# A change to a kernel

A Trainium2 kernel in Tile for eight cores. Each change is traced through the code before it is run; then its result is given, and at the end why.

## The inputs

From the reference program:

~~~python
kernel_name = 'mk_audio_tower_d1_tok_audfeat1024_r4_4cb25a'
~~~

The reference program's inputs, by name, type and shape, before any split over the cores:

~~~text
x: bfloat16 [32, 375, 256]
L0_tok_Wv: bfloat16 [256, 256]
L0_tok_bv: bfloat16 [256]
L0_tok_Wo: bfloat16 [256, 256]
L0_tok_bo: bfloat16 [256]
L0_tok_decay_w: bfloat16 [32]
L0_attn_wq: bfloat16 [256, 256]
L0_attn_bq: bfloat16 [256]
L0_attn_wk: bfloat16 [256, 256]
L0_attn_bk: bfloat16 [256]
L0_attn_wv: bfloat16 [256, 256]
L0_attn_bv: bfloat16 [256]
L0_attn_wo: bfloat16 [256, 256]
L0_attn_bo: bfloat16 [256]
L0_ffn_router_w: bfloat16 [256, 16]
L0_ffn_wg_r: bfloat16 [16, 256, 64]
L0_ffn_wu_r: bfloat16 [16, 256, 64]
L0_ffn_wd_r: bfloat16 [16, 64, 256]
L0_ffn_wg_s: bfloat16 [2, 256, 128]
L0_ffn_wu_s: bfloat16 [2, 256, 128]
L0_ffn_wd_s: bfloat16 [2, 128, 256]
~~~

## The kernel

This version passes the check below.

~~~python
import concourse.bass as bass
import concourse.tile as tile
from concourse import mybir
F32 = mybir.dt.float32
BF = mybir.dt.bfloat16
HF = mybir.dt.float16
ALU = mybir.AluOpType
ACTF = mybir.ActivationFunctionType
NS = 4
T = 376
TP = 384
D = 256
NH = 16
def input_shard_spec():
    return {"x": (("core_a", "core_b", "hbm"), None, None)}
def kernel(tc, ins, outs):
    nc = tc.nc
    out = outs[0]
    x = ins["x"]
    def col2(ap):
        return ap.rearrange("(k p) -> p k", p=128)
    wz_d = nc.dram_tensor("wz_scratch", [1, 288], BF)
    comb_d = [nc.dram_tensor(f"comb_scratch{s}", [16, TP], BF) for s in range(NS)]
    with (
        tc.sbuf_pool(name="const", bufs=1) as cp,
        tc.sbuf_pool(name="seq", bufs=1) as sp,
        tc.sbuf_pool(name="work", bufs=2) as wp,
        tc.psum_pool(name="psc", bufs=2) as psc,
        tc.psum_pool(name="pgu", bufs=3) as pgu,
        tc.psum_pool(name="ppv", bufs=1) as ppv,
        tc.psum_pool(name="pmm", bufs=2) as pmm,
    ):
        ident = cp.tile([128, 128], BF, name="ident")
        nc.gpsimd.memset(ident[:], 0.0)
        nc.gpsimd.affine_select(out=ident[:], in_=ident[:], compare_op=ALU.not_equal, fill=1.0, base=0,
                                pattern=[[-1, 128]], channel_multiplier=1)
        identh = cp.tile([128, 128], HF, name="identh")
        nc.vector.tensor_copy(identh[:], ident[:])
        zrow = cp.tile([1, 288], BF, name="zrow")
        nc.vector.memset(zrow[:], 0.0)
        nc.sync.dma_start(out=wz_d[:, 127:159], in_=ins["L0_tok_decay_w"][:].rearrange("(o n) -> o n", o=1))
        nc.sync.dma_start(out=wz_d[:, 0:127], in_=zrow[0:1, 0:127])
        nc.sync.dma_start(out=wz_d[:, 159:288], in_=zrow[0:1, 159:288])
        xs = []
        for s in range(NS):
            xt = sp.tile([128, 3, D], BF, name=f"x{s}")
            xs.append(xt)
        def load_x(s, eng):
            eng.dma_start(out=xs[s][:, 0:2, :], in_=x[s, 0:256, :].rearrange("(c p) d -> p c d", p=128))
            eng.dma_start(out=xs[s][0:119, 2, :], in_=x[s, 256:375, :])
        def wload(name, src, shape, eng):
            t = cp.tile(shape, BF, name=name)
            eng.dma_start(out=t[:], in_=src)
            return t
        kp = "(k p) n -> p k n"
        wo_t = wload("wot", ins["L0_tok_Wo"][:, :].rearrange(kp, p=128), [128, 2, D], nc.scalar)
        wv_t = wload("wvt", ins["L0_tok_Wv"][:, :].rearrange(kp, p=128), [128, 2, D], nc.scalar)
        load_x(0, nc.sync)
        wbc = cp.tile([128, 32], BF, name="wbc")
        nc.gpsimd.dma_start(out=wbc[:], in_=ins["L0_tok_decay_w"][:].rearrange("(o n) -> o n", o=1).broadcast_to([128, 32]))
        hk = cp.tile([128, 160], BF, name="hk")
        nc.sync.dma_start(out=hk[:], in_=bass.AP(wz_d, 0, [[1, 128], [1, 160]]))
        def cload(name, src):
            t = cp.tile([128, 2], BF, name=name)
            nc.gpsimd.dma_start(out=t[:], in_=col2(src), allow_slow_non_contiguous=True)
            return t
        bv_t = cload("bvt", ins["L0_tok_bv"][:])
        bo_t = cp.tile([128, D], BF, name="bot")
        nc.gpsimd.dma_start(out=bo_t[:], in_=ins["L0_tok_bo"][:].rearrange("(o n) -> o n", o=1).broadcast_to([128, D]))
        wq = wload("wq", ins["L0_attn_wq"][:, :].rearrange(kp, p=128), [128, 2, D], nc.sync)
        wk = wload("wk", ins["L0_attn_wk"][:, :].rearrange(kp, p=128), [128, 2, D], nc.sync)
        wv = wload("wv", ins["L0_attn_wv"][:, :].rearrange(kp, p=128), [128, 2, D], nc.sync)
        bq = cload("bq", ins["L0_attn_bq"][:])
        bk = cload("bk", ins["L0_attn_bk"][:])
        bva = cload("bva", ins["L0_attn_bv"][:])
        bo_a = cp.tile([128, D], BF, name="boa")
        nc.gpsimd.dma_start(out=bo_a[:], in_=ins["L0_attn_bo"][:].rearrange("(o n) -> o n", o=1).broadcast_to([128, D]))
        load_x(1, nc.sync)
        wo = wload("wo", ins["L0_attn_wo"][:, :].rearrange(kp, p=128), [128, 2, D], nc.sync)
        rw = wload("rw", ins["L0_ffn_router_w"][:, :].rearrange(kp, p=128), [128, 2, 16], nc.sync)
        load_x(2, nc.sync)
        load_x(3, nc.sync)
        wg = cp.tile([128, 2, 1280], BF, name="wg")
        wu = cp.tile([128, 2, 1280], BF, name="wu")
        wd = cp.tile([128, 10, D], BF, name="wd")
        for t, r, sh in ((wg, "L0_ffn_wg_r", "L0_ffn_wg_s"), (wu, "L0_ffn_wu_r", "L0_ffn_wu_s")):
            for k in range(2):
                nc.sync.dma_start(
                    out=t[:, k, 1024:1280].rearrange("p (n m) -> p n m", m=128),
                    in_=ins[sh][:, 128 * k:128 * (k + 1), :].rearrange("n p m -> p n m"))
                nc.sync.dma_start(
                    out=t[:, k, 0:1024].rearrange("p (e m) -> p e m", m=64),
                    in_=ins[r][:, 128 * k:128 * (k + 1), :].rearrange("e p m -> p e m"))
        nc.sync.dma_start(out=wd[:, 0:8, :], in_=ins["L0_ffn_wd_r"][:, :, :].rearrange("e m d -> (e m) d").rearrange("(c p) d -> p c d", p=128))
        nc.sync.dma_start(out=wd[:, 8:10, :], in_=ins["L0_ffn_wd_s"][:, :, :].rearrange("n p d -> p n d"))
        sel = cp.tile([16, 1024], BF, name="sel")
        nc.gpsimd.tensor_copy(sel[:].rearrange("p (e m) -> p e m", m=64), ident[0:16, 0:16].unsqueeze(2).broadcast_to([16, 16, 64]))
        mhalf = cp.tile([128, 3], F32, name="mhalf")
        nc.gpsimd.memset(mhalf[:], -0.5)
        band = cp.tile([128, 160], BF, name="band")
        nc.vector.tensor_copy(band[:], hk[:, ::-1])
        sumw = cp.tile([128, 1], F32, name="sumw")
        nc.vector.tensor_reduce(out=sumw[:], in_=wbc[:], axis=mybir.AxisListType.X, op=ALU.add)
        woT = cp.tile([128, 2, D], BF, name="woT")
        for jk in range(2):
            pt = pmm.tile([128, 512], F32, tag="mm", name="ps")
            ptb = pt[:].bitcast(BF)
            for ok in range(2):
                nc.tensor.transpose(ptb[:, 128 * ok:128 * ok + 128], wo_t[:, ok, 128 * jk:128 * jk + 128], ident[:])
            nc.vector.tensor_copy(woT[:, jk, :], ptb[:, 0:256])
        wc = cp.tile([128, 2, D], HF, name="wc")
        for ik in range(2):
            pt = pmm.tile([128, 512], F32, tag="mm", name="ps")
            for jk in range(2):
                nc.tensor.matmul(pt[:, 0:256], lhsT=wv_t[:, jk, 128 * ik:128 * ik + 128], rhs=woT[:, jk, :],
                                 start=(jk == 0), stop=(jk == 1))
            nc.vector.tensor_copy(wc[:, ik, :], pt[:, 0:256])
        bc = cp.tile([128, D], F32, name="bc")
        pt = pmm.tile([128, 512], F32, tag="mm", name="ps")
        for jk in range(2):
            nc.tensor.matmul(pt[:, 0:256], lhsT=bv_t[:, jk:jk + 1].broadcast_to([128, 128]), rhs=woT[:, jk, :],
                             start=(jk == 0), stop=(jk == 1))
        nc.vector.scalar_tensor_tensor(out=bc[:], in0=pt[:, 0:256], scalar=sumw[:], in1=bo_t[:], op0=ALU.mult, op1=ALU.add)
        boe = cp.tile([128, D], F32, name="boe")
        def make_boe():
            pt = pmm.tile([128, 512], F32, tag="mm", name="ps")
            for jk in range(2):
                nc.tensor.matmul(pt[:, 0:256], lhsT=bva[:, jk:jk + 1].broadcast_to([128, 128]), rhs=wo[:, jk, :],
                                 start=(jk == 0), stop=(jk == 1))
            nc.vector.tensor_tensor(out=boe[:], in0=pt[:, 0:256], in1=bo_a[:], op=ALU.add)
        bqf = cp.tile([128, 2], F32, name="bqf")
        bkf = cp.tile([128, 2], F32, name="bkf")
        nc.vector.tensor_copy(bqf[:], bq[:])
        nc.vector.tensor_copy(bkf[:], bk[:])
        mask8 = cp.tile([128, 8], F32, name="mask8")
        nc.gpsimd.memset(mask8[:], 1.0)
        nc.gpsimd.affine_select(out=mask8[:], in_=mask8[:], compare_op=ALU.is_ge, fill=0.0, base=0,
                                pattern=[[-16, 8]], channel_multiplier=1)
        nc.gpsimd.affine_select(out=mask8[:], in_=mask8[:], compare_op=ALU.is_ge, fill=0.0, base=15,
                                pattern=[[16, 8]], channel_multiplier=-1)
        kpad_all = sp.tile([128, NS, NH, TP], HF, name="kpad")
        vaug_all = sp.tile([128, NS, 3, NH, 17], HF, name="vaug")
        qT_all = sp.tile([128, NS, 2, TP], HF, name="qT")
        h_all = sp.tile([128, NS, 3, D], F32, name="h")
        kpads = [kpad_all[:, i] for i in range(NS)]
        vaugs = [vaug_all[:, i] for i in range(NS)]
        for i in range(NS):
            nc.gpsimd.memset(vaugs[i][:, :, :, 16:17], 1.0)
            if i:
                (nc.vector if i == 1 else nc.gpsimd).memset(kpads[i].bitcast(mybir.dt.uint32), 0)
        bounds = cp.tile([1, NS], F32, name="bounds")
        flag = cp.tile([1, 1], mybir.dt.int32, name="flag")
        st = [dict() for _ in range(NS)]
        def layernorm(src, dst, tagp):
            stats = wp.tile([128, 3, 6], F32, tag=tagp + "st", name="stats")
            mv = wp.tile([128, 3, 2], F32, tag=tagp + "mv", name="mv")
            rstd = wp.tile([128, 3], F32, tag=tagp + "rs", name="rstd")
            for m in range(3):
                nc.vector.bn_stats(out=stats[:, m, :], in_=src[:, m, :])
                nc.vector.bn_aggr(out=mv[:, m, :], in_=stats[:, m, :])
            nc.gpsimd.tensor_scalar(out=rstd[:], in0=mv[:, :, 1], scalar1=1e-5, scalar2=None, op0=ALU.add)
            nc.gpsimd.tensor_tensor(out=rstd[:], in0=rstd[:], in1=mhalf[:], op=ALU.pow)
            for m in range(3):
                nc.vector.tensor_scalar(out=dst[:, m, :], in0=src[:, m, :], scalar1=mv[:, m, 0:1],
                                        scalar2=rstd[:, m:m + 1], op0=ALU.subtract, op1=ALU.mult)
        def transpose_tiles(src, dst):
            pt = pmm.tile([128, 512], F32, tag="mm", name="ps")
            ptb = pt[:].bitcast(HF)[:, 0:2 * TP].rearrange("p (k t) -> p k t", k=2)
            for k in range(2):
                for m in range(3):
                    nc.tensor.transpose(ptb[:, k, 128 * m:128 * m + 128], src[:, m, 128 * k:128 * k + 128], identh[:])
            nc.scalar.copy(out=dst[:], in_=ptb)
        def add_boe(s):
            h = st[s]["h"]
            nc.gpsimd.tensor_tensor(out=h, in0=h, in1=boe[:].unsqueeze(1).broadcast_to([128, 3, D]), op=ALU.add)
        def phase_a(s):
            xt = xs[s]
            sT = wp.tile([128, 2, TP], HF, tag="sT", name="sT")
            for dk in range(2):
                pt = pgu.tile([128, 512], F32, tag="gu", name="ps")
                for m in range(3):
                    kk = 128 if m < 2 else 119
                    nc.tensor.matmul(pt[:, 128 * m:128 * m + 128], lhsT=xt[0:kk, m, 128 * dk:128 * dk + 128],
                                     rhs=band[0:kk, 0:128], start=True, stop=(m == 0))
                    if m:
                        nc.tensor.matmul(pt[:, 128 * m:128 * m + 32], lhsT=xt[:, m - 1, 128 * dk:128 * dk + 128],
                                         rhs=band[:, 128:160], start=False, stop=True)
                nc.scalar.copy(out=sT[:, dk, :], in_=pt[:, 0:TP])
            yield
            h = h_all[:, s]
            st[s]["h"] = h
            for m in range(3):
                pt = pmm.tile([128, 512], F32, tag="mm", name="ps")
                for dk in range(2):
                    nc.tensor.matmul(pt[:, 0:256], lhsT=sT[:, dk, 128 * m:128 * m + 128], rhs=wc[:, dk, :],
                                     start=(dk == 0), stop=(dk == 1))
                nc.vector.tensor_tensor(out=h[:, m, :], in0=pt[:, 0:256], in1=bc[:], op=ALU.add)
            xn = wp.tile([128, 3, D], HF, tag="xn", name="xn", bufs=3)
            yield
            layernorm(h, xn, "a")
            yield
            xnT = wp.tile([128, 2, TP], HF, tag="xT", name="xnT", bufs=3)
            transpose_tiles(xn, xnT)
            yield
            qT = qT_all[:, s]
            kT = wp.tile([128, 2, TP], HF, tag="kT", name="kT")
            kpad = kpads[s]
            for w_, b_, o_ in ((wk, bkf, kT), (wq, bqf, qT)):
                for hh in range(2):
                    pt = pgu.tile([128, 512], F32, tag="gu", name="ps")
                    for k in range(2):
                        nc.tensor.matmul(pt[:, 0:TP], lhsT=w_[:, k, 128 * hh:128 * hh + 128], rhs=xnT[:, k, :],
                                         start=(k == 0), stop=(k == 1))
                    if w_ is wq:
                        nc.scalar.activation(out=o_[:, hh, :], in_=pt[:, 0:TP], func=ACTF.Identity, bias=b_[:, hh:hh + 1])
                    else:
                        nc.vector.tensor_scalar(out=o_[:, hh, :], in0=pt[:, 0:TP], scalar1=b_[:, hh:hh + 1], scalar2=None, op0=ALU.add)
                    if w_ is wk:
                        for j in range(8):
                            if s == 0:
                                nc.vector.tensor_scalar(out=kpad[:, hh * 8 + j, :], in0=kT[:, hh, :], scalar1=mask8[:, j:j + 1],
                                                        scalar2=None, op0=ALU.mult)
                            else:
                                nc.sync.dma_start(out=kpad[16 * j:16 * j + 16, hh * 8 + j, :], in_=kT[16 * j:16 * j + 16, hh, :])
                    yield
            va = vaugs[s]
            for m in range(3):
                pt = pmm.tile([128, 512], F32, tag="mm", name="ps")
                for k in range(2):
                    nc.tensor.matmul(pt[:, 0:256], lhsT=xnT[:, k, 128 * m:128 * m + 128], rhs=wv[:, k, :],
                                     start=(k == 0), stop=(k == 1))
                nc.scalar.copy(out=va[:, m, :, 0:16], in_=pt[:, 0:256].rearrange("p (h e) -> p h e", e=16))
                yield
            qa = wp.tile([128, 2], F32, tag="qa", name="qa")
            ka = wp.tile([128, 2], F32, tag="ka", name="ka")
            AX = mybir.AxisListType.X
            nc.vector.tensor_reduce(out=qa[:], in_=qT, axis=AX, op=ALU.max, apply_absolute_value=True)
            nc.vector.tensor_reduce(out=ka[:], in_=kT[:], axis=AX, op=ALU.max, apply_absolute_value=True)
            nc.vector.tensor_tensor(out=qa[:], in0=qa[:], in1=ka[:], op=ALU.mult)
            pb = pmm.tile([128, 512], F32, tag="mm", name="ps")
            for hh in range(2):
                nc.tensor.matmul(pb[0:1, 8 * hh:8 * hh + 8], lhsT=qa[:, hh:hh + 1], rhs=mask8[:], start=True, stop=True)
            nc.vector.tensor_reduce(out=bounds[0:1, s:s + 1], in_=pb[0:1, 0:16], axis=AX, op=ALU.max)
            st[s].update(qT=qT, kpad=kpad, va=va)
            if s:
                add_boe(s)
            yield
        BLK = {(0, 0): 0, (0, 1): 1, (0, 2): 2, (1, 1): 3, (1, 2): 4, (2, 2): 5}
        def pv_stage(P, g, va, attn):
            pv = ppv.tile([128, 512], F32, tag="pv", name="pv")
            pvv = pv[:, 0:3 * 68].rearrange("p (m j e) -> p m j e", m=3, e=17)
            for j in range(4):
                for m in range(3):
                    for c in range(m + 1):
                        kk = 128 if c < 2 else 120
                        b = BLK[(c, m)]
                        nc.tensor.matmul(pvv[:, m, j, :], lhsT=P[0:kk, j, 128 * b:128 * b + 128],
                                         rhs=va[0:kk, c, 4 * g + j, :], start=(c == 0), stop=(c == m))
            rc = wp.tile([128, 3, 4], F32, tag="rc", name="rc")
            nc.vector.reciprocal(out=rc[:], in_=pvv[:, :, :, 16])
            nc.vector.tensor_tensor(out=attn[:, :, 64 * g:64 * g + 64].rearrange("p m (j e) -> p m j e", e=16),
                                    in0=pvv[:, :, :, 0:16], in1=rc[:].unsqueeze(3).broadcast_to([128, 3, 4, 16]), op=ALU.mult)
        def attention(s):
            qT, kpad, va = st[s]["qT"], st[s]["kpad"], st[s]["va"]
            attn = wp.tile([128, 3, D], HF, tag="attn", name="attn", bufs=2)
            st[s]["attn"] = attn
            for g in range(4):
                P = wp.tile([128, 4, 768], BF, tag="P", name="P", bufs=3)
                st[s]["P"] = P
                for j in range(4):
                    hd = 4 * g + j
                    hh = hd // 8
                    p0 = psc.tile([128, 512], F32, tag="sc", name="psc")
                    nc.tensor.matmul(p0[:, 0:384], lhsT=kpad[:, hd, 0:128], rhs=qT[:, hh, :], start=True, stop=True)
                    nc.scalar.activation(out=P[:, j, 0:384], in_=p0[:, 0:384], func=ACTF.Exp, scale=0.25)
                    p1 = psc.tile([128, 512], F32, tag="sc", name="psc")
                    nc.tensor.matmul(p1[:, 0:256], lhsT=kpad[:, hd, 128:256], rhs=qT[:, hh, 128:384], start=True, stop=True)
                    nc.tensor.matmul(p1[:, 256:384], lhsT=kpad[:, hd, 256:384], rhs=qT[:, hh, 256:384], start=True, stop=True)
                    nc.scalar.activation(out=P[:, j, 384:768], in_=p1[:, 0:384], func=ACTF.Exp, scale=0.25)
                    yield
                for b in (0, 3, 5):
                    blk = P[:, :, 128 * b:128 * b + 128]
                    nc.gpsimd.affine_select(out=blk, in_=blk, compare_op=ALU.is_ge, fill=0.0, base=0,
                                            pattern=[[0, 4], [1, 128]], channel_multiplier=-1)
                pv_stage(P, g, va, attn)
                yield
        def true_max_attention(s):
            one = bass.ds(s, 1)
            qT, kpad, va, h = (t[:, one].squeeze(1) for t in (qT_all, kpad_all, vaug_all, h_all))
            attn = wp.tile([128, 3, D], HF, tag="slow_at", name="attn", bufs=1)
            with tc.For_i(0, 2, 1) as hh, tc.For_i(0, 8, 1) as j:
                hd = hh * 8 + j
                P = wp.tile([128, 4, 768], BF, tag="P", name="P", bufs=3)
                for m in range(3):
                    n = 128 * (m + 1)
                    ps = pmm.tile([128, 512], F32, tag="mm", name="ps")
                    nc.tensor.matmul(ps[:, 0:n], lhsT=qT[:, bass.ds(hh, 1), 128 * m:128 * m + 128].squeeze(1),
                                     rhs=kpad[:, bass.ds(hd, 1), 0:n].squeeze(1), start=True, stop=True)
                    sc = wp.tile([128, TP], F32, tag="slow_sc", name="sc", bufs=1)
                    nc.vector.tensor_scalar(out=sc[:, 0:n], in0=ps[:, 0:n], scalar1=0.25, scalar2=None, op0=ALU.mult)
                    dg = sc[:, 128 * m:128 * m + 128]
                    nc.gpsimd.affine_select(out=dg, in_=dg, compare_op=ALU.is_ge, fill=-1e30, base=0,
                                            pattern=[[-1, 128]], channel_multiplier=1)
                    nm = wp.tile([128, 1], F32, tag="slow_nm", name="nm", bufs=1)
                    nc.vector.tensor_reduce(out=nm[:], in_=sc[:, 0:n], axis=mybir.AxisListType.X, op=ALU.max, negate=True)
                    Pq = wp.tile([128, TP], BF, tag="slow_p", name="Pq", bufs=1)
                    nc.scalar.activation(out=Pq[:, 0:n], in_=sc[:, 0:n], func=ACTF.Exp, bias=nm[:])
                    pt = pmm.tile([128, 512], F32, tag="mm", name="ps")
                    ptb = pt[:].bitcast(BF)
                    for c in range(m + 1):
                        nc.tensor.transpose(ptb[:, 128 * c:128 * c + 128], Pq[:, 128 * c:128 * c + 128], ident[:])
                    nc.vector.tensor_copy(P[:, m, 0:n], ptb[:, 0:n])
                pv = ppv.tile([128, 512], F32, tag="pv", name="pv")
                for m in range(3):
                    for c in range(m + 1):
                        kk = 128 if c < 2 else 120
                        nc.tensor.matmul(pv[:, 17 * m:17 * m + 17], lhsT=P[0:kk, m, 128 * c:128 * c + 128],
                                         rhs=va[0:kk, c, bass.ds(hd, 1), :].squeeze(1), start=(c == 0), stop=(c == m))
                pvv = pv[:, 0:51].rearrange("p (m e) -> p m e", e=17)
                rc = wp.tile([128, 3, 4], F32, tag="rc", name="rc")
                nc.vector.reciprocal(out=rc[:, :, 0], in_=pvv[:, :, 16])
                nc.vector.tensor_tensor(out=attn[:].rearrange("p m (h e) -> p m h e", e=16)[:, :, bass.ds(hd, 1), :].squeeze(2),
                                        in0=pvv[:, :, 0:16], in1=rc[:, :, 0:1].broadcast_to([128, 3, 16]), op=ALU.mult)
            aT = wp.tile([128, 2, TP], HF, tag="xT", name="aT", bufs=3)
            transpose_tiles(attn, aT)
            for m in range(3):
                pt = pmm.tile([128, 512], F32, tag="mm", name="ps")
                for k in range(2):
                    nc.tensor.matmul(pt[:, 0:256], lhsT=aT[:, k, 128 * m:128 * m + 128], rhs=wo[:, k, :],
                                     start=(k == 0), stop=(k == 1))
                nc.vector.tensor_tensor(out=h[:, m, :], in0=pt[:, 0:256], in1=h[:, m, :], op=ALU.add)
        def guard(started):
            bm = wp.tile([1, 1], F32, tag="bm", name="bm")
            nc.vector.tensor_reduce(out=bm[:], in_=bounds[:], axis=mybir.AxisListType.X, op=ALU.max)
            nc.vector.tensor_scalar(out=flag[:], in0=bm[:], scalar1=240.0, scalar2=None, op0=ALU.is_gt)
            fl = nc.values_load(flag[0:1, 0:1], min_val=0, max_val=1)
            with tc.If(fl > 0):
                with tc.For_i(0, NS, 1) as s:
                    true_max_attention(s)
                for s in range(NS):
                    nc.vector.memset(st[s]["va"][:, :, :, 0:16], 0.0)
                    nc.vector.memset(st[s]["qT"], 0.0)
                    if s in started:
                        nc.vector.memset(st[s]["attn"][:], 0.0)
                nc.vector.memset(st[started[-1]]["P"][:], 1.0)
        def post_a(s):
            attn, h = st[s]["attn"], st[s]["h"]
            aT = wp.tile([128, 2, TP], HF, tag="xT", name="aT", bufs=3)
            transpose_tiles(attn, aT)
            h2 = h
            for m in range(3):
                pt = pmm.tile([128, 512], F32, tag="mm", name="ps")
                for k in range(2):
                    nc.tensor.matmul(pt[:, 0:256], lhsT=aT[:, k, 128 * m:128 * m + 128], rhs=wo[:, k, :],
                                     start=(k == 0), stop=(k == 1))
                nc.vector.tensor_tensor(out=h2[:, m, :], in0=pt[:, 0:256], in1=h[:, m, :], op=ALU.add)
                yield
            xn = wp.tile([128, 3, D], HF, tag="xn", name="xn2", bufs=3)
            layernorm(h2, xn, "b")
            yield
            xT = wp.tile([128, 2, TP], HF, tag="xT", name="x2T", bufs=3)
            transpose_tiles(xn, xT)
            yield
            pr = pmm.tile([128, 512], F32, tag="mm", name="ps")
            for m in range(3):
                for k in range(2):
                    nc.tensor.matmul(pr[:, 16 * m:16 * m + 16], lhsT=xT[:, k, 128 * m:128 * m + 128], rhs=rw[:, k, :],
                                     start=(k == 0), stop=(k == 1))
            lg = wp.tile([128, 3, 16], F32, tag="lg", name="lg")
            nc.vector.tensor_copy(lg[:], pr[:, 0:48].rearrange("p (m e) -> p m e", e=16))
            yield
            mx = wp.tile([128, 3, 8], F32, tag="mx", name="mx")
            for m in range(3):
                nc.vector.max(out=mx[:, m, :], in_=lg[:, m, :])
            ex = wp.tile([128, 3, 16], F32, tag="ex", name="ex")
            nc.vector.tensor_tensor(out=ex[:], in0=lg[:], in1=mx[:, :, 0:1].broadcast_to([128, 3, 16]), op=ALU.subtract)
            nc.scalar.activation(out=ex[:], in_=ex[:], func=ACTF.Exp)
            Z = wp.tile([128, 3], F32, tag="Z", name="Z")
            nc.vector.tensor_reduce(out=Z[:], in_=ex[:], axis=mybir.AxisListType.X, op=ALU.add)
            mk = wp.tile([128, 3, 16], F32, tag="mk", name="mk")
            nc.vector.tensor_tensor(out=mk[:], in0=lg[:], in1=mx[:, :, 1:2].broadcast_to([128, 3, 16]), op=ALU.is_ge)
            nc.vector.tensor_tensor(out=mk[:], in0=mk[:], in1=ex[:], op=ALU.mult)
            S = wp.tile([128, 3], F32, tag="S", name="S")
            nc.vector.tensor_reduce(out=S[:], in_=mk[:], axis=mybir.AxisListType.X, op=ALU.add)
            nc.vector.scalar_tensor_tensor(out=S[:], in0=Z[:], scalar=1e-9, in1=S[:], op0=ALU.mult, op1=ALU.add)
            nc.vector.reciprocal(out=S[:], in_=S[:])
            cb = wp.tile([128, 3, 16], BF, tag="cb", name="cb")
            nc.vector.scalar_tensor_tensor(out=cb[:], in0=mk[:], scalar=1.0, in1=S[:].unsqueeze(2).broadcast_to([128, 3, 16]),
                                           op0=ALU.mult, op1=ALU.mult)
            yield
            pc = pmm.tile([128, 512], F32, tag="mm", name="ps")
            pcb = pc[:].bitcast(BF)
            for m in range(3):
                nc.tensor.transpose(pcb[0:16, 128 * m:128 * m + 128], cb[:, m, :], ident[:])
            cT = wp.tile([16, TP], BF, tag="cT", name="cT", bufs=1)
            nc.vector.tensor_copy(cT[:], pcb[0:16, 0:TP])
            cbB = wp.tile([128, 8, TP], BF, tag="cbB", name="cbB")
            if s == NS - 1:
                for c in range(8):
                    pb = psc.tile([128, 512], F32, tag="sc", name="psc")
                    nc.tensor.matmul(pb[:, 0:TP], lhsT=sel[:, 128 * c:128 * c + 128],
                                     rhs=cT[:], start=True, stop=True)
                    nc.scalar.copy(out=cbB[:, c, :], in_=pb[:, 0:TP])
            else:
                nc.sync.dma_start(out=comb_d[s][:, :], in_=cT[:])
                for e2 in range(2):
                    nc.sync.dma_start(out=cbB[64 * e2:64 * e2 + 64, :, :],
                                      in_=comb_d[s][:, :].rearrange("(c e) t -> e c t", e=2)[e2:e2 + 1, :, :].broadcast_to([64, 8, TP]))
            st[s].update(h2=h2, xT=xT, cbB=cbB)
            yield
        def ffn(s, silu):
            h2, xT, cbB = st[s]["h2"], st[s]["xT"], st[s]["cbB"]
            hT = wp.tile([128, 10, TP], BF, tag="hT", name="hT")
            for c in (8, 9, 0, 1, 2, 3, 4, 5, 6, 7):
                pg = pgu.tile([128, 512], F32, tag="gu", name="ps")
                for k in range(2):
                    nc.tensor.matmul(pg[:, 0:TP], lhsT=wg[:, k, 128 * c:128 * c + 128], rhs=xT[:, k, :], start=(k == 0), stop=(k == 1))
                pu = psc.tile([128, 512], F32, tag="sc", name="psc") if s == NS - 1 else pgu.tile([128, 512], F32, tag="gu", name="ps")
                for k in range(2):
                    nc.tensor.matmul(pu[:, 0:TP], lhsT=wu[:, k, 128 * c:128 * c + 128], rhs=xT[:, k, :], start=(k == 0), stop=(k == 1))
                th = wp.tile([128, TP], BF, tag="th", name="th", bufs=3)
                dst = hT[:, c, :]
                if silu:
                    nc.scalar.activation(out=th[:], in_=pg[:, 0:TP], func=ACTF.Silu)
                    nc.vector.tensor_tensor(out=dst, in0=th[:], in1=pu[:, 0:TP], op=ALU.mult)
                else:
                    nc.scalar.activation(out=th[:], in_=pg[:, 0:TP], func=ACTF.Tanh, scale=0.5)
                    sg = wp.tile([128, TP], BF, tag="sg", name="sg", bufs=3)
                    nc.vector.scalar_tensor_tensor(out=sg[:], in0=th[:], scalar=1.0, in1=pg[:, 0:TP], op0=ALU.add, op1=ALU.mult)
                    nc.vector.scalar_tensor_tensor(out=dst, in0=sg[:], scalar=0.5, in1=pu[:, 0:TP], op0=ALU.mult, op1=ALU.mult)
                if c < 8:
                    eng = nc.vector if silu or c % 2 == 0 else nc.gpsimd
                    eng.tensor_tensor(out=hT[:, c, :], in0=dst, in1=cbB[:, c, :], op=ALU.mult)
                yield
            o = xs[s]
            last = s == NS - 1
            for m in range(3):
                pt = pmm.tile([128, 512], F32, tag="mm", name="ps")
                for i, c in enumerate((8, 9, 0, 1, 2, 3, 4, 5, 6, 7)):
                    nc.tensor.matmul(pt[:, 0:256], lhsT=hT[:, c, 128 * m:128 * m + 128], rhs=wd[:, c, :], start=(i == 0), stop=(i == 9))
                nc.vector.tensor_tensor(out=o[:, m, :], in0=pt[:, 0:256], in1=h2[:, m, :], op=ALU.add)
                if last:
                    gather(s, o, m, m + 1)
                yield
            if not last:
                gather(s, o, 0, 3)
            if s % 2:
                cc_state["ctx"].__exit__(None, None, None)
                if not last:
                    open_cc(4)
        evs = [sp.tile([128, 8, 3, D], BF, name=f"every{i}") for i in range(2)]
        cc_state = {}
        def open_cc(sems):
            ctx = tc.collective(replica_groups=[list(range(8))], shared_outs=[e[:] for e in evs], sems=sems)
            cc_state["cc"] = ctx.__enter__()
            cc_state["ctx"] = ctx
        def gather(s, o, m0, m1):
            cc = cc_state["cc"]
            sem = cc.sems[s % 2 + m0]
            ev = evs[s % 2]
            src, dst = o[:, m0:m1, :], ev[:, :, m0:m1, :]
            inc = cc.remote_dma_broadcast_einops(dst, src, remote_sem=sem, repeat="R p m d -> S p R m d")
            cc.wait_inc(sem, inc, acquire=[dst])
            ov = out[:, :, :].rearrange("(r s) t d -> s r t d", s=NS)
            for m in range(m0, m1):
                n = min(128, T - 128 * m)
                nc.sync.dma_start(out=ov[s, :, 128 * m:128 * m + n, :].rearrange("r p d -> p r d"), in_=ev[0:n, :, m, :])
        def run(*gens):
            for g in gens:
                for _ in g:
                    pass
        def chain(*gens):
            for g in gens:
                yield from g
        def take(g, n):
            for _ in range(n):
                try:
                    next(g)
                except StopIteration:
                    return
                yield
        def weave(*pairs):
            live = [[g, n, 0] for g, n in pairs]
            while live:
                e = min(live, key=lambda z: z[2] / z[1])
                try:
                    next(e[0])
                    e[2] += 1
                except StopIteration:
                    live.remove(e)
        NA, NATT, NPA, NF = 12, 20, 8, 13
        open_cc(2)
        f = [ffn(s, s == NS - 1) for s in range(NS)]
        a0, a1 = attention(0), attention(1)
        pa1 = phase_a(1)
        pa0 = phase_a(0)
        run(take(pa0, 3))
        weave((pa0, 8), (take(pa1, 2), 3))
        make_boe()
        add_boe(0)
        weave((take(a0, 15), 15), (pa1, 9), (phase_a(2), 9), (phase_a(3), 8))
        run(a0)
        run(take(a1, 9))
        guard((0, 1))
        weave((a1, 11), (post_a(0), NPA))
        weave((attention(2), NATT), (f[0], NF), (post_a(1), 12))
        weave((attention(3), NATT), (f[1], NF), (post_a(2), 14))
        weave((f[2], NF), (post_a(3), 20))
        run(f[3])
~~~

## The check

Each version is built for the chip and then run in the instruction-level simulator with its race detector on. The run must end, and the outputs must be finite and agree with the reference within bounds. A version can fail by a data race, a semaphore race, a deadlock, NaN or inf, wrong values, a read of memory that it has not written, or a refusal by the build. The simulator fills memory that was never written with NaN and refuses most reads of bytes that still belong to an earlier tile. Tile gives a tile its slot at its first write; tiles of one tag take their slots in the order in which the code first writes them, while other ready work may be reordered; a deadlock over slots is found when the kernel is built.

## Change 1, to the kernel above

~~~diff
--- before.py
+++ after.py
@@ -410,35 +410,36 @@
             yield
         def ffn(s, silu):
             h2, xT, cbB = st[s]["h2"], st[s]["xT"], st[s]["cbB"]
-            hT = wp.tile([128, 10, TP], BF, tag="hT", name="hT")
+            hT = wp.tile([128, 10, T], BF, tag="hT", name="hT")
             for c in (8, 9, 0, 1, 2, 3, 4, 5, 6, 7):
                 pg = pgu.tile([128, 512], F32, tag="gu", name="ps")
                 for k in range(2):
-                    nc.tensor.matmul(pg[:, 0:TP], lhsT=wg[:, k, 128 * c:128 * c + 128], rhs=xT[:, k, :], start=(k == 0), stop=(k == 1))
+                    nc.tensor.matmul(pg[:, 0:T], lhsT=wg[:, k, 128 * c:128 * c + 128], rhs=xT[:, k, 0:T], start=(k == 0), stop=(k == 1))
                 pu = psc.tile([128, 512], F32, tag="sc", name="psc") if s == NS - 1 else pgu.tile([128, 512], F32, tag="gu", name="ps")
                 for k in range(2):
-                    nc.tensor.matmul(pu[:, 0:TP], lhsT=wu[:, k, 128 * c:128 * c + 128], rhs=xT[:, k, :], start=(k == 0), stop=(k == 1))
-                th = wp.tile([128, TP], BF, tag="th", name="th", bufs=3)
+                    nc.tensor.matmul(pu[:, 0:T], lhsT=wu[:, k, 128 * c:128 * c + 128], rhs=xT[:, k, 0:T], start=(k == 0), stop=(k == 1))
+                th = wp.tile([128, T], BF, tag="th", name="th", bufs=3)
                 dst = hT[:, c, :]
                 if silu:
-                    nc.scalar.activation(out=th[:], in_=pg[:, 0:TP], func=ACTF.Silu)
-                    nc.vector.tensor_tensor(out=dst, in0=th[:], in1=pu[:, 0:TP], op=ALU.mult)
+                    nc.scalar.activation(out=th[:], in_=pg[:, 0:T], func=ACTF.Silu)
+                    nc.vector.tensor_tensor(out=dst, in0=th[:], in1=pu[:, 0:T], op=ALU.mult)
                 else:
-                    nc.scalar.activation(out=th[:], in_=pg[:, 0:TP], func=ACTF.Tanh, scale=0.5)
-                    sg = wp.tile([128, TP], BF, tag="sg", name="sg", bufs=3)
-                    nc.vector.scalar_tensor_tensor(out=sg[:], in0=th[:], scalar=1.0, in1=pg[:, 0:TP], op0=ALU.add, op1=ALU.mult)
-                    nc.vector.scalar_tensor_tensor(out=dst, in0=sg[:], scalar=0.5, in1=pu[:, 0:TP], op0=ALU.mult, op1=ALU.mult)
+                    nc.scalar.activation(out=th[:], in_=pg[:, 0:T], func=ACTF.Tanh, scale=0.5)
+                    sg = wp.tile([128, T], BF, tag="sg", name="sg", bufs=3)
+                    nc.vector.scalar_tensor_tensor(out=sg[:], in0=th[:], scalar=1.0, in1=pg[:, 0:T], op0=ALU.add, op1=ALU.mult)
+                    nc.vector.scalar_tensor_tensor(out=dst, in0=sg[:], scalar=0.5, in1=pu[:, 0:T], op0=ALU.mult, op1=ALU.mult)
                 if c < 8:
                     eng = nc.vector if silu or c % 2 == 0 else nc.gpsimd
-                    eng.tensor_tensor(out=hT[:, c, :], in0=dst, in1=cbB[:, c, :], op=ALU.mult)
+                    eng.tensor_tensor(out=hT[:, c, :], in0=dst, in1=cbB[:, c, 0:T], op=ALU.mult)
                 yield
             o = xs[s]
             last = s == NS - 1
             for m in range(3):
+                n = min(128, T - 128 * m)
                 pt = pmm.tile([128, 512], F32, tag="mm", name="ps")
                 for i, c in enumerate((8, 9, 0, 1, 2, 3, 4, 5, 6, 7)):
-                    nc.tensor.matmul(pt[:, 0:256], lhsT=hT[:, c, 128 * m:128 * m + 128], rhs=wd[:, c, :], start=(i == 0), stop=(i == 9))
-                nc.vector.tensor_tensor(out=o[:, m, :], in0=pt[:, 0:256], in1=h2[:, m, :], op=ALU.add)
+                    nc.tensor.matmul(pt[0:n, 0:256], lhsT=hT[:, c, 128 * m:128 * m + n], rhs=wd[:, c, :], start=(i == 0), stop=(i == 9))
+                nc.vector.tensor_tensor(out=o[0:n, m, :], in0=pt[0:n, 0:256], in1=h2[0:n, m, :], op=ALU.add)
                 if last:
                     gather(s, o, m, m + 1)
                 yield
@@ -498,11 +499,9 @@
         weave((pa0, 8), (take(pa1, 2), 3))
         make_boe()
         add_boe(0)
-        weave((take(a0, 15), 15), (pa1, 9), (phase_a(2), 9), (phase_a(3), 8))
-        run(a0)
-        run(take(a1, 9))
-        guard((0, 1))
-        weave((a1, 11), (post_a(0), NPA))
+        weave((take(a0, 9), 9), (pa1, 16), (phase_a(2), 16), (phase_a(3), 15))
+        guard((0,))
+        weave((chain(a0, a1), 31), (post_a(0), 14))
         weave((attention(2), NATT), (f[0], NF), (post_a(1), 12))
         weave((attention(3), NATT), (f[1], NF), (post_a(2), 14))
         weave((f[2], NF), (post_a(3), 20))
~~~

### Trace

1. The diff in order.
 - `hT` shrinks from `[128, 10, 384]` to `[128, 10, 376]`, tag "hT".
 - Gate and up matmuls write `[:, 0:376]` of a "gu" or "sc" bank and read `xT[:, k, 0:T]`.
 - `th`, `sg`, and the Silu, Tanh and multiply operands shrink to 376; `cbB` is read at `0:T`.
 - The down projection gets `n = min(128, T - 128 * m)`: `lhsT` takes n columns, `pt[0:n, 0:256]` is written, and `o[0:n, m, :]` is written from `h2[0:n, m, :]`.
 - The main schedule takes 9 steps of `a0` instead of 15, with new weights.
 - `run(a0)` and `run(take(a1, 9))` go away.
 - `guard((0, 1))` becomes `guard((0,))`.
 - `weave((a1, 11), (post_a(0), NPA))` becomes `weave((chain(a0, a1), 31), (post_a(0), 14))`.

2. `hT` shapes. For m = 0, 1, 2, n is 128, 128, 120, so the slices of `hT[:, c, ...]` are 0:128, 128:256 and 256:376. The last ends exactly at the new width. Each chunk c writes all 376 columns of `dst`, and the `cbB` multiply uses 376 on both inputs. 376 fp32 values are 1504 bytes, inside a 2 KiB bank. Shapes agree and each operand stays on its former engine.

3. Partial down projection. The accumulation group has start at i = 0 and stop at i = 9, always on `pt[0:n, 0:256]`. With n = 120 the Trainium skill's PSUM page rounds the cleared region up to four quadrants; nothing reads partitions 120 to 127 of `pt`, since the add takes `pt[0:n, ...]`. The accumulation is intact.

4. Who writes rows 120 to 127 of `o[:, 2, :]`? `o = xs[s]`. `load_x` writes `xs[s][0:119, 2, :]`, and the add now writes `o[0:120, 2, :]`. No other line writes `xs`. `gather` takes `src = o[:, m0:m1, :]` with all 128 partitions; for s = 0 it is called with (0, 3), and for s = 3 with (2, 3) at the end. The broadcast therefore reads eight partitions of chunk 2 that no line has written. The final store takes `ev[0:n, :, m, :]` with n = 120, so these bytes never get to `out`, but the broadcast itself still reads them. Finding one: an unwritten read, late in the run, on every schedule.

5. Does the earlier guard have what it needs? `attention` yields five times a group: four for j and one after `pv_stage`. Nine steps of `a0` end group 0 and all four j steps of group 1, so `st[0]["P"]` is the group 1 tile, and `attn` has had its first write, columns 0:64. The weave runs until every generator is exhausted, so phases 1, 2 and 3 are complete: `bounds[0, 0:4]` is written (entry 0 by `pa0`), `st[s]["va"]` and `st[s]["qT"]` exist for all s, and `boe` is added for each s. `started[-1]` is 0, so the P memset names a live tile.

6. Does the slow path run out of P slots? "P" has 3 slots. Group 0 took the first, group 1 the second, and the slow loop's P takes the third. The group 1 tile stays held until its own `pv_stage`, which follows the guard. The slow loop's three slow tags have their own slots, and "rc" has two. No wait cycle is visible.

7. Would the dropped `attn` memset of sequence 1 matter? With `started` equal to (0,), `st[1]["attn"]` does not exist yet at the guard. Later `a1` computes with `qT` zero and the value columns zero; the ones column stays 1, so the denominator is positive and `attn` is 0. That path remains consistent.

8. The changed weave by hand. `live` starts as `[chain, 31, 0]` and `[post_a(0), 14, 0]`. Both ratios are 0, and `min` returns the first, so chain runs once. That resumes `a0` after its ninth yield: the selects for blocks 0, 3, 5 run, then `pv_stage(P, 1, va, attn)`, which writes `attn[:, :, 64:128]`, then yield. The ratios are now 1/31 and 0/14, so `post_a(0)` runs next.

9. What does that first step of `post_a(0)` read? It executes `attn, h = st[s]["attn"], st[s]["h"]`, then `transpose_tiles(attn, aT)`, whose loop reads `src[:, m, 128 * k:128 * k + 128]` for k = 0 and 1. For k = 0 it needs columns 0:128, written by groups 0 and 1. For k = 1 it needs columns 128:256, which groups 2 and 3 write. Group 2's `pv_stage` is five chain steps later (the sixth) and group 3's is the eleventh.

10. Could an earlier line have filled columns 128:256? The only other writer of `st[0]["attn"]` is the guard's `memset(st[s]["attn"][:], 0.0)`, inside `tc.If(fl > 0)`, which is taken only when the bound exceeds 240. The tag "attn" in the work pool has 2 slots, and this is the first tile of the tag, so the slot has no earlier contents. The deleted `run(a0)` was what put all four groups ahead of `post_a(0)`.

11. Could the scheduler's dependency tracking still put groups 2 and 3 first? Tracking follows the order in which the code issues accesses. The transposes are issued before those writes, so the later `pv_stage` writes become write-after-read and must wait for the transposes. The order is fixed the wrong way. The transposes read unwritten SBUF, NaN in the simulator.

12. Rest of the schedule. `post_a(0)` finishes inside this weave before `f[0]` starts, and `post_a(1)` follows a complete `a1`, so the later weaves keep their producers ahead.

13. Weighing. Two reads of unwritten memory are forecast: columns 128:256 of `attn` in the first step of `post_a(0)`, and rows 120 to 127 of `xs[s]` in the broadcast. The first is met earlier and is certain whenever the guard branch is not taken; the second is certain on every path. Only the first bears on the output's values. The forecast is an unwritten read.

Verdict before the run: it reads memory that it has not written, or goes out of bounds (chance of passing: 2 in 100).

### Result

The version produced NaN or inf.

~~~text
concourse.bass_interp.WorkerFailure: Worker process crashed during simulation: 1 (exit code 1), 2 (exit code 1), 3 (exit code 1), 4 (exit code 1), 5 (exit code 1), 6 (exit code 1), 7 (exit code 1), 8 (exit code 1)
Worker 1 raised bass_rust.NonfiniteError: ps_932 has 49152 nan elements, 50%
(The other workers' errors are in this exception's `raised`, and on stderr.)
~~~

## Trying a fix

Steps 9 to 11 found this. `ps_932` is the copy's PSUM input in `transpose_tiles`: 2 x 384 columns on 128 partitions are 98304 elements, and the k = 1 half is the 49152 NaN. `a0` must finish before `post_a(0)`. Step 4's eight unwritten rows need mending too.

~~~diff
--- before.py
+++ after.py
@@ -45,4 +45,5 @@
         for s in range(NS):
             xt = sp.tile([128, 3, D], BF, name=f"x{s}")
+            nc.vector.memset(xt[96:128, 2, :], 0.0)
             xs.append(xt)
         def load_x(s, eng):
@@ -502,5 +503,6 @@
         weave((take(a0, 9), 9), (pa1, 16), (phase_a(2), 16), (phase_a(3), 15))
         guard((0,))
-        weave((chain(a0, a1), 31), (post_a(0), 14))
+        run(a0)
+        weave((a1, NATT), (post_a(0), 14))
         weave((attention(2), NATT), (f[0], NF), (post_a(1), 12))
         weave((attention(3), NATT), (f[1], NF), (post_a(2), 14))
~~~

Running the last 11 steps of `a0` first writes all 256 columns of `attn` before the transposes, on both guard paths. The memset covers rows 96 to 127 of chunk 2; `load_x` then rewrites 96 to 118, and rows 120 to 127 stay zero for the broadcast. No tile is added. The early guard, the 376-column work and the later weaves stay. The remaining risk is a slot wait in the new order or a fault hidden by the NaN. Chance of passing: 88 in 100.

The patched version passed the check.

The run confirms that the order and the memset together pass; it tested neither hunk alone and was not made on a chip. `run(a0)` cures the fault, since all four groups are issued before `post_a(0)`. It gives up weaving the last 11 steps of `a0` with `post_a(0)`, while the early guard and the 376-column work stay. The memset gives rows 120 to 127 of each `xs[s]` chunk 2 a writer. As step 4 found, these bytes never get to `out`, so that hunk changes no output value on a chip and only removes a read of unwritten memory.

## Why change 1 failed

By the check's text, memory never written holds NaN. Tile's dependency tracking orders accesses to a tile as the code issues them, so a later writer cannot supply an earlier read. Before the change, `run(a0)` and the full-width add into `o[:, m, :]` protected the two places.

A chip would be harmed too where the guard's branch is not taken: the code issues these transposes before the writes, so heads 8 to 15 of sequence 0 would be projected by `wo` from leftover SBUF bytes and added to `h` (not run).

The trace in hindsight. The forecast was right as to cause: an unwritten read, which the check reported as NaN in the transposed tile. Steps 8 to 10 decided it, by running the weave by hand and finding columns 128:256 without a writer; step 11 closed the doubt about reordering. The second finding, step 4's rows 120 to 127 of `xs[s]` read by the broadcast, was not reached by the failing run. The patched version does not have it, because its `memset` covers partitions 96 to 127 before `load_x`; no run shows how the check would have reported it.

To carry over. When a completed generator is instead woven with its consumer, run the weave's picks by hand and check, for each step of the consumer, that every element it reads has a writer issued before it. When a write is narrowed, check the same for every later read of the full tile.
